# A change to a kernel

A Trainium2 kernel in raw Bass. Each change is traced through the code before it is run; then its result is given, and at the end why.

## The inputs

The reference program's inputs, by name, type and shape:

~~~text
x: float32 [8, 128, 256]
ctx_2048: float32 [8, 128, 256]
mask_BxSxS2_ff0: float32 [8, 128, 128]
mask_BxS2_bk0: bool [8, 128]
g_xattn: float32 [4]
g_ffn: float32 [4]
L0_xattn_ssm_kernel: float32 [16, 256]
L0_xattn_D: float32 [16]
L0_ffn_router_w: float32 [32, 256]
L0_ffn_e_bias: float32 [32]
L0_ffn_W_gate: float32 [32, 256, 128]
L0_ffn_W_up: float32 [32, 256, 128]
L0_ffn_W_down: float32 [32, 128, 256]
L0_ffn_shared_gate: float32 [256, 256]
L0_ffn_shared_up: float32 [256, 256]
L0_ffn_shared_down: float32 [256, 256]
L1_xattn_Wq: float32 [256, 256]
L1_xattn_bq: float32 [256]
L1_xattn_Wkv: float32 [256, 512]
L1_xattn_bkv: float32 [512]
L1_xattn_Wp: float32 [256, 256]
L1_xattn_bp: float32 [256]
L1_ffn_router_w: float32 [16, 256]
L1_ffn_router_bias: float32 [16]
L1_ffn_Wu: float32 [16, 256, 128]
L1_ffn_Wg: float32 [16, 256, 128]
L1_ffn_Wd: float32 [16, 128, 256]
L1_ffn_Su: float32 [1, 256, 256]
L1_ffn_Sg: float32 [1, 256, 256]
L1_ffn_Sd: float32 [1, 256, 256]
L2_xattn_Wq: float32 [256, 256]
L2_xattn_bq: float32 [256]
L2_xattn_Wk: float32 [256, 256]
L2_xattn_bk: float32 [256]
L2_xattn_Wv: float32 [256, 256]
L2_xattn_bv: float32 [256]
L2_ffn_gate_w: float32 [1024, 256]
L2_ffn_gate_b: float32 [1024]
L2_ffn_val_w: float32 [1024, 256]
L2_ffn_val_b: float32 [1024]
L2_ffn_out_w: float32 [256, 1024]
L2_ffn_out_b: float32 [256]
L3_ffn_Wg: float32 [256, 8]
L3_ffn_w1: float32 [8, 256, 1024]
L3_ffn_w2: float32 [8, 1024, 256]
~~~

## The kernel

This version passes the check below. Parts that the changes do not touch are left out, as marked.

~~~python
from contextlib import ExitStack
import concourse.bass as bass
from concourse import mybir
P = 128
NT = 8
T = P * NT
D = 256
DC = D // P
LN_EPS = 1e-5
MAGIC = 12582912.0
F32 = mybir.dt.float32
BF16 = mybir.dt.bfloat16
# ... lines 13 to 22 left out
        self.eng, self.sem, self.n = eng, sem, 0
# ... lines 24 to 31 left out
def build(nc, A, out):
    ctx = ExitStack()
    sems = {}
    def sem(name):
        if name not in sems:
            sems[name] = ctx.enter_context(nc.semaphore(name))
        return sems[name]
    def sb(name, shape, dt=F32):
        return ctx.enter_context(nc.sbuf_tensor(name, shape, dt))
    with ctx:
# ... lines 42 to 45 left out
        xnT = sb("xnT", [P, DC, T])
        ctok = sb("ctok", [P, NT, D])
        cT = sb("cT", [P, DC, T])
# ... lines 49 to 61 left out
        both = sb("both", [P, ARENA + WRING])
# ... lines 63 to 75 left out
            def bf16(self, *shape):
                n = 1
                for s in shape:
                    n *= s
                words = (n + 1) // 2
                v = self.buf[:, self.at:self.at + words].bitcast(BF16)
                self.at += words
                assert self.at <= self.size, self.at
                return shaped(v, shape)
# ... lines 85 to 124 left out
        def ln_scalar(act, k, meanwhile=None):
# ... lines 126 to 129 left out
            if k != 5:
                evacuate_T(act, xnT, sem("xnT_blocks"), sem("xnT_ready"), turned(k))
# ... lines 132 to 153 left out
        cTr = r.f32(DC, T)
# ... lines 155 to 158 left out
        z = r.f32(DC, T)
# ... lines 160 to 236 left out
        def l0x_vector(dve, seq):
            ln_vector(dve, seq, 0)
            dve.wait_ge(sem("xnT_ready"), 4)
            for h in range(H0):
# ... lines 241 to 244 left out
                for c in range(DC):
                    q = xnT[:, c, :].rearrange("p (b s) -> p b s", b=NT)[:, :, h * HD0:(h + 1) * HD0]
# ... lines 247 to 268 left out
        class Moe:
            BIG = 8192.0
            def __init__(self, name, E, K, C, gate, rows_buf, r, stores, earlier=None):
# ... lines 272 to 278 left out
                self.x_dram = nc.dram_tensor(f"{name}_x_dram", [self.slots + K * T, D], F32)
# ... lines 280 to 300 left out
            def sem(self, what):
                return sem(f"moe_{what}")
# ... lines 303 to 313 left out
            def constants(self, pool):
                nc.gpsimd.iota(self.code_base[:], pattern=[[-self.C, self.E]], base=int(self.BIG), channel_multiplier=0,
                               allow_small_or_imprecise_dtypes=True).then_inc(self.sem("consts"), 1)
                nc.gpsimd.iota(self.spare[:], pattern=[[P, NT], [T, self.K]], base=self.slots, channel_multiplier=1,
# ... lines 318 to 416 left out
        class Dense:
            def __init__(self, name, n, gate, w, loaded, hid, scratch, scale=None, earlier=0, ends=False):
                self.name, self.n, self.gate, self.w, self.loaded = name, n, gate, w, loaded
                self.hid, self.scratch, self.scale, self.earlier = hid, scratch, scale, earlier
                self.ends = ends
            def sem(self, what):
                return sem(f"dense_{what}")
# ... lines 424 to 426 left out
            def up_tensor(self, pe, m):
                w = self.w(m)
                self.loaded(pe, m)
                for half in range(2):
# ... lines 431 to 433 left out
                    for j in range(2):
                        for c in range(DC):
                            last = nc.tensor.matmul(bank[2 * half + j][:], w[:, (j * DC + c) * P:(j * DC + c + 1) * P],
                                                    xnT[:, c, half * 512:(half + 1) * 512], start=(c == 0), stop=(c == DC - 1))
# ... lines 438 to 465 left out
            def vector(self, dve, seq):
# ... lines 467 to 474 left out
                def down(m):
                    for v in range(4 * m, 4 * m + 4):
# ... lines 477 to 483 left out
                        if self.scale is None:
# ... lines 485 to 488 left out
                        else:
                            for i in range(2):
                                ins = nc.vector.scalar_tensor_tensor(x[:, t + i, :], bank[4 + v % 4][:, i * D:(i + 1) * D],
                                                                     self.scale(m, t + i), x[:, t + i, :], ALU.mult, ALU.add)
# ... lines 493 to 509 left out
        before = sb("before", [P, P], BF16)
# ... lines 511 to 529 left out
        sh_hid = r.f32(2, T)
# ... lines 531 to 569 left out
        def l0f_tensor(pe):
# ... lines 571 to 573 left out
            for t in range(NT):
                for c in range(DC):
                    last = nc.tensor.matmul(bank[4][:, t * E0:(t + 1) * E0], xnT[:, c, t * P:(t + 1) * P], rw0[:, c, :],
# ... lines 577 to 663 left out
            seq.step(nc.vector.tensor_tensor(moe0.weight, moe0.sel, scores0, ALU.mult))
            seq.step(nc.vector.tensor_reduce(wsum, moe0.weight, AX.X, ALU.add))
            seq.step(nc.vector.tensor_scalar(wsum, wsum, 1e-20, None, ALU.add))
            seq.step(nc.vector.reciprocal(wsum, wsum))
            seq.step(nc.vector.scalar_tensor_tensor(moe0.weight, moe0.weight, 2.5, bcast(wsum, 2, E0), ALU.mult, ALU.mult))
            moe0.slots_vector(dve, seq, bank[5])
            shared0.vector(dve, seq)
            l1x_values_vector(dve, seq)
            seq.step(nc.vector.memset(exp_h, 0.0))
            moe0.wait(dve, "rowsT_ready", (moe0.blocks + 3) // 4 * DC)
            with dve.Fori(0, E0 // RING0) as it:
                def slots(s):
                    nc.vector.tensor_copy(exp_x[:, s % 4], moe0.rowsT[:, :, bass.ds((it * RING0 + s) * C0, C0)]).then_inc(sem("exp_x_ready"), 1)
                slots(0)
                slots(1)
                for s in range(RING0 + 1):
                    e = it * RING0 + s
                    if s + 2 < RING0:
                        slots(s + 2)
                    if s < RING0:
                        dve.wait_ge(sem("block_silu_done"), e + 1)
                        if s >= 2:
                            dve.wait_ge(sem("block_h_turned"), e - 1)
                        nc.vector.tensor_tensor(exp_h[0:C0, s % 2, :], exp_s[0:C0, s % 2, :], bank[s % 2][0:C0, P:2 * P], ALU.mult)\
                          .then_inc(sem("block_h_ready"), 1)
                    if s:
                        dve.wait_ge(sem("block_h_turned"), e)
                        if s >= 3:
                            dve.wait_ge(sem("block_down_done"), e - 2)
                        nc.vector.tensor_copy(exp_hT[:, (s - 1) % 2, :], bank[4 + (s - 1) % 2][:, 0:C0]).then_inc(sem("block_hT_ready"), 1)
            combine0_vector(dve, seq)
        def top_mask(seq, val, top8, rep, n, k, mask):
            for t in range(NT):
                seq.mark(nc.vector.max(top8[:, t, :], val[:, t, 0:n]))
            seq.wait()
            seq.step(nc.vector.memset(top8[:, :, k:8], NONE))
            for t in range(NT):
                seq.mark(nc.vector.match_replace(rep[:, t, :], top8[:, t, :], val[:, t, :], TAKEN))
            seq.wait()
            seq.step(nc.vector.tensor_scalar(mask, rep[:, :, 0:n], TAKEN, None, ALU.is_equal))
        NB3 = 31
        block_no = sb("block_no", [1, NB3])
        H2, HD2 = 16, 16
        ROWS = 64
        wq2 = sb("wq2", [P, DC, D])
        wkv2 = sb("wkv2", [P, DC, 2 * D])
        wp2 = sb("wp2", [P, DC, D])
        bqk2 = sb("bqk2", [P, 2, D])
        bv2 = sb("bv2", [P, DC])
        sv2 = sb("sv2", [P, DC])
        isv2 = sb("isv2", [P, DC])
        r = Region(arena, ARENA)
        kT2 = r.bf16(H2 // 2, T)
        v2 = r.f16(NT * D).rearrange("p (t d) -> p t d", t=NT)
        am2 = r.f32(NT * H2)
        s2 = r.f32(NT * H2)
        is2 = r.f32(NT * H2)
        zs2 = r.f32(H2, NT)
        rz2 = r.f32(H2, NT)
        ns2 = r.f32(H2 * NT)
        bias2 = r.f32(H2 * NT)
        qz2_words = arena[:, r.at:r.at + H2 // 2 * T].rearrange("p (a n) -> p a n", a=2)
        qz2 = r.bf16(2, H2 // 2, T)
        rv = Region(wring, 10 * 1024)
        rv.at = RING0 * 768
        vT2 = rv.f32(DC, T)
        vi2 = rv.bf16(DC, T)
        amk2 = rv.f32(NT * H2)
        sk2 = rv.f32(NT * H2)
        isk2 = rv.f32(NT * H2)
        rv = Region(wring, RING0 * 768)
        kf2 = rv.f32(NT, D)
        ka2 = rv.bf16(NT, H2, ROWS)
        overlay = r.at
        qf2 = r.f32(NT, D)
        qa2 = r.bf16(NT, H2, ROWS)
        r = Region(arena, ARENA)
        r.at = overlay
        SRING2, ESLOTS2, RSLOTS2 = 3, 3, 5
        LAG2, TURN_LAG2, COPY_LAG2, VCOPY_LAG2 = 6, 4, 3, 5
# ... lines 744 to 749 stand in the diff
        def bf(i):
            return bank[i].bitcast(BF16)
        def turned_by_tensor(n):
            return n % 3 == 2
        def copied_by_vector(n):
            return turned_by_tensor(n) and n // 3 % 2 == 1
        def tensor_turns(n):
            return sum(turned_by_tensor(m) for m in range(n))
        def scores_at(n):
            a = 2 * (n % SRING2)
            return psum[:, a * 512:a * 512 + T]
        GH2 = 512 // (NT * HD2)
        def l1x_sync(sp):
            sp.wait_ge(sem("small_consts"), 4)
            for dst, src in ((wq2[:], A["l1_wq"].rearrange("(c p) n -> p c n", p=P)),
                             (wkv2[:], A["l1_wkv"].rearrange("(c p) n -> p c n", p=P)),
                             (wp2[:], A["l1_wp"].rearrange("(c p) n -> p c n", p=P)),
                             (bqk2[:, 0, :], A["l1_bq"].rearrange("(o n) -> o n", o=1).to_broadcast([P, D])),
                             (bqk2[:, 1, :], A["l1_bkv"][0:D].rearrange("(o n) -> o n", o=1).to_broadcast([P, D])),
                             (bv2[:], A["l1_bv"]),
                             (bp2[0:1, :], A["l1_bp"].rearrange("(o n) -> o n", o=1))):
                sp.dma_start(dst, src).then_inc(sem("l1x_loaded"), 16)
        L1X_LOADS = 16 * 7
        def l1x_gpsimd(pool):
            nc.gpsimd.memset(minus_base[:], -HALF_BASE).then_inc(sem("small_consts"), 1)
            nc.gpsimd.memset(identh[:], 0.0).then_inc(sem("small_consts"), 1)
            pool.wait_ge(sem("small_consts"), 8)
            nc.gpsimd.affine_select(out=identh[:], in_=identh[:], compare_op=ALU.not_equal, fill=1.0, base=0,
                                    pattern=[[-1, P]], channel_multiplier=1).then_inc(sem("small_consts"), 1)
            nc.gpsimd.iota(block_no[:], pattern=[[1, NB3]], base=0, channel_multiplier=0,
                           allow_small_or_imprecise_dtypes=True).then_inc(sem("small_consts"), 1)
            moe0.wait(pool, "added", NT * K0)
            nc.gpsimd.memset(qa2.rearrange("p t h r -> p (t h) r")[:, :, 3 * HD2:ROWS], 0.0).then_inc(sem("pads2_ready"), 1)
            pool.wait_ge(sem("pads2_ready"), 1)
            nc.gpsimd.memset(qz2_words[ROWS:P, 0], 0.0).then_inc(sem("pads2_ready"), 1)
            nc.gpsimd.memset(qz2_words[0:ROWS, 1], 0.0).then_inc(sem("pads2_ready"), 1)
            pool.wait_ge(sem("pads2_ready"), 3)
        def l1x_rounds_gpsimd(pool):
            for n in range(H2 * NT):
                pool.wait_ge(sem("e2_ready"), n + 1)
                if n:
                    pool.wait_ge(sem("r2_ready"), n)
                if n >= RSLOTS2:
                    if turned_by_tensor(n - RSLOTS2):
                        pool.wait_ge(sem("rT2_blocks"), tensor_turns(n - RSLOTS2 + 1))
                    else:
                        turned2(pool, n - RSLOTS2)
                nc.gpsimd.tensor_scalar(r2[n % RSLOTS2], e2[:, n % ESLOTS2, :], 255.0, HALF_BASE, ALU.mult, ALU.add).then_inc(sem("r2_ready"), 1)
        def turned2(eng, n):
            if turned_by_tensor(n):
                eng.wait_ge(sem("rT2_copied"), tensor_turns(n + 1))
            else:
                by_dma = sum(not turned_by_tensor(m) for m in range(n % RSLOTS2, n + 1, RSLOTS2))
                eng.wait_ge(sem(f"rT2_ready{n % RSLOTS2}"), 16 * by_dma)
        def l1x_turn_sync(sp, n):
            sp.wait_ge(sem("r2_ready"), n + 1)
            if n >= RSLOTS2:
                sp.wait_ge(sem("values2_done"), n - RSLOTS2 + 1)
            sp.dma_start_transpose(rT2[n % RSLOTS2].rearrange("p (j q) -> p j q", j=NT), r2[n % RSLOTS2])\
              .then_inc(sem(f"rT2_ready{n % RSLOTS2}"), 16)
        def pair_copied(eng, n):
            eng.wait_ge(sem("qkT2_ready"), n + 1)
            if n >= H2 // 2:
                eng.wait_ge(sem("qT2_ready"), n + 1 - H2 // 2)
        def l1x_values_tensor(pe):
            pe.wait_ge(sem("l1x_loaded"), L1X_LOADS)
            for f in range(DC):
                for half in range(2):
                    for c in range(DC):
                        last = nc.tensor.matmul(bank[2 * f + half], wkv2[:, c, D + f * P:D + (f + 1) * P],
                                                cT[:, c, half * 512:(half + 1) * 512], start=(c == 0), stop=(c == DC - 1))
                    last.then_inc(sem("v2_done"), 1)
            pe.wait_ge(sem("vf2_ready"), 4)
        def l1x_tensor(pe):
            def project(first, src, w):
                for t in range(NT):
                    for c in range(DC):
                        last = nc.tensor.matmul(bank[first + t // 2][:, t % 2 * D:(t % 2 + 1) * D], src[:, c, t * P:(t + 1) * P],
                                                w[:, c, :], start=(c == 0), stop=(c == DC - 1))
                    if t % 2:
# ... lines 830 to 843 left out
            project(0, xnT, wq2[:])
# ... lines 845 to 854 left out
            turn_pairs(qa2, range(H2 // 2, H2))
            pe.wait_ge(sem("v2_ready"), 2)
            pe.wait_ge(sem("pads2_ready"), 3)
            pair_copied(pe, H2 - 1)
            def scores(n):
                h, t = n // NT, n % NT
                if n >= SRING2:
                    pe.wait_ge(sem("e2_ready"), n - SRING2 + 1)
                for half in range(2):
                    last = nc.tensor.matmul(bank[2 * (n % SRING2) + half], qz2[:, h % 2, h // 2, t * P:(t + 1) * P],
                                            kT2[:, h // 2, half * 512:(half + 1) * 512], start=True, stop=True)
                last.then_inc(sem("scores2_done"), 1)
            def turn(n):
                pe.wait_ge(sem("r2_ready"), n + 1)
                if tensor_turns(n):
                    pe.wait_ge(sem("rT2_copied"), tensor_turns(n))
                for j in range(NT):
                    last = nc.tensor.transpose(bank[7].bitcast(F16)[:, j * P:(j + 1) * P], r2[n % RSLOTS2][:, j * P:(j + 1) * P], identh[:])
                last.then_inc(sem("rT2_blocks"), 1)
            def values(n):
                h, t = n // NT, n % NT
                g = h // GH2
                turned2(pe, n)
                if t == 0 and h % GH2 == 0 and g:
                    pe.wait_ge(sem("o2_ready"), g)
                dst = bank[6][:, (h % GH2 * NT + t) * HD2:(h % GH2 * NT + t + 1) * HD2]
                for j in range(NT):
                    of_block = v2[:, j, h * HD2:(h + 1) * HD2]
                    nc.tensor.matmul(dst, rT2[n % RSLOTS2][:, j * P:(j + 1) * P], of_block, start=(j == 0), stop=False)
                    last = nc.tensor.matmul(dst, minus_base[:], of_block, start=False, stop=(j == NT - 1))
                last.then_inc(sem("values2_done"), 1)
            U = H2 * NT
            pe.wait_ge(sem("small_consts"), 9)
            for n in range(U + LAG2):
                if n < U:
                    scores(n)
                if TURN_LAG2 <= n < U + TURN_LAG2 and turned_by_tensor(n - TURN_LAG2):
                    turn(n - TURN_LAG2)
                if n >= LAG2:
                    values(n - LAG2)
            pe.wait_ge(sem("o2_ready"), H2 // GH2)
            pe.wait_ge(sem("small_consts"), 6)
            transpose_T(pe, o2, sem("oT2_blocks"))
            pe.wait_ge(sem("oT2_ready"), 4)
            for t in range(NT):
                ps = bank[4 + t // 2][:, t % 2 * D:(t % 2 + 1) * D]
                nc.tensor.matmul(ps, first_row[:], bp2[:], start=True, stop=False)
                for c in range(DC):
                    last = nc.tensor.matmul(ps, oT2[:, c, t * P:(t + 1) * P], wp2[:, c, :], start=False, stop=(c == DC - 1))
                if t % 2:
                    last.then_inc(sem("proj2_done"), 1)
        def l1x_values_scalar(act):
            act.wait_ge(sem("l1x_loaded"), L1X_LOADS)
            for f in range(DC):
                for half in range(2):
                    act.wait_ge(sem("v2_done"), 2 * f + half + 1)
                    nc.scalar.activation(vT2[:, f, half * 512:(half + 1) * 512], bank[2 * f + half], ACT.Identity,
                                         bias=bv2[:, f:f + 1]).then_inc(sem("vf2_ready"), 1)
        def l1x_scalar(act):
            kd = kf2.rearrange("p t (h d) -> p (t h) d", h=H2)
            ka = ka2.rearrange("p t h r -> p (t h) r")
            for i in range(2):
                act.wait_ge(sem("kd2_ready"), i + 1)
                nc.scalar.copy(ka[:, :, i * HD2:(i + 1) * HD2], kd).then_inc(sem("ka2_high"), 1)
            def copy_pairs(numbers):
                for n in numbers:
                    act.wait_ge(sem("qkT2_blocks"), n + 1)
                    if n < H2 // 2:
                        nc.scalar.copy(kT2[:, n, :], bf(4 + n % 4)).then_inc(sem("qkT2_ready"), 1)
                    else:
                        nc.scalar.copy(qz2[0:ROWS, 0, n % 8, :], bf(4 + n % 4)[0:ROWS]).then_inc(sem("qkT2_ready"), 1)
            ln_scalar(act, 2, lambda: copy_pairs(range(4)))
            copy_pairs(range(4, H2 // 2))
            for b in range(2):
                act.wait_ge(sem("v2_blocks"), b + 1)
                nc.scalar.copy(v2[:, 4 * b:4 * b + 4, :].rearrange("p t d -> p (t d)"), bf(b)).then_inc(sem("v2_ready"), 1)
            copy_pairs(range(H2 // 2, H2))
            def exp(n):
                h, t = n // NT, n % NT
                act.wait_ge(sem("bias2_ready"), n + 1)
# ... lines 935 to 941 stand in the diff
                    act.wait_ge(sem("values2_done"), n - RSLOTS2 + 1)
                nc.scalar.copy(rT2[n % RSLOTS2], bank[7].bitcast(F16)).then_inc(sem("rT2_copied"), 1)
            U = H2 * NT
            for n in range(U + COPY_LAG2):
                if n < U:
                    exp(n)
                if n >= COPY_LAG2 and turned_by_tensor(n - COPY_LAG2) and not copied_by_vector(n - COPY_LAG2):
                    copy_T(n - COPY_LAG2)
            for half in range(2):
                for c in range(DC):
                    act.wait_ge(sem("oT2_blocks"), 2 * half + c + 1)
                    nc.scalar.activation(oT2[:, c, half * 512:(half + 1) * 512], bank[2 * half + c], ACT.Copy,
                                         scale=sv2[:, c:c + 1]).then_inc(sem("oT2_ready"), 1)
        def l1x_values_vector(dve, seq):
            dve.wait_ge(sem("vf2_ready"), 4)
            seq.step(nc.vector.tensor_reduce(sv2[:], vT2, AX.X, ALU.max, apply_absolute_value=True))
            seq.step(nc.vector.tensor_scalar(sv2[:], sv2[:], 1.0 / 127.0, 1e-8, ALU.mult, ALU.max))
            seq.step(nc.vector.reciprocal(isv2[:], sv2[:]))
            for c in range(DC):
                seq.mark(nc.vector.tensor_scalar(vT2[:, c, :], vT2[:, c, :], isv2[:, c:c + 1], MAGIC, ALU.mult, ALU.add))
            seq.wait()
            nc.vector.tensor_scalar(vi2, vT2, MAGIC, None, ALU.subtract).then_inc(sem("vi2_ready"), 1)
        def take2(dve, seq, j, dst, first, n, banks=4):
            for b in range(banks):
                dve.wait_ge(sem("qk2_done"), n + b + 1)
                seq.mark(nc.vector.tensor_tensor(dst[:, 2 * b:2 * b + 2, :], bank[first + b].rearrange("p (a d) -> p a d", a=2),
                                                 bcast(bqk2[:, j, :], 1, 2), ALU.add))
            seq.wait()
            nc.vector.engine_nop().then_inc(sem("qkf2_ready"), banks)
        def steps2(seq, src, am, s, inv, scale):
            seq.step(nc.vector.tensor_reduce(am, src.rearrange("p t (h d) -> p (t h) d", h=H2), AX.X, ALU.max, apply_absolute_value=True))
            seq.step(nc.vector.tensor_scalar(s, am, scale / 127.0, 1e-8, ALU.mult, ALU.max))
            seq.step(nc.vector.reciprocal(inv, s))
            if scale != 1.0:
                seq.step(nc.vector.tensor_scalar(inv, inv, scale, None, ALU.mult))
        def times2(src, by):
            v3 = src.rearrange("p t (h d) -> p (t h) d", h=H2)
            return nc.vector.tensor_tensor(v3, v3, bcast(by, 2, HD2), ALU.mult)
        def round2(src):
            flat = src.rearrange("p t d -> p (t d)")
            return nc.vector.tensor_scalar(flat, flat, MAGIC, MAGIC, ALU.add, ALU.subtract)
        def combine0_vector(dve, seq):
            k3 = kf2.rearrange("p t (h d) -> p (t h) d", h=H2)
            ka = ka2.rearrange("p t h r -> p (t h) r")
            def part(i):
                dve.wait_ge(sem("ka2_high"), i + 1)
                dve.wait_ge(sem("kd2_ready"), i + 1)
                return nc.vector.tensor_tensor(k3 if i == 0 else ka[:, :, 2 * HD2:3 * HD2], k3,
                                               ka[:, :, i * HD2:(i + 1) * HD2], ALU.subtract)
            meanwhile = (
                (2, lambda: seq.mark(nc.vector.memset(ka[:, :, 3 * HD2:ROWS], 0.0))),
                (4, lambda: take2(dve, seq, 1, kf2, 4, 0)),
                (8, lambda: steps2(seq, kf2, amk2, sk2, isk2, 1.0)),
                (13, lambda: seq.step(times2(kf2, isk2))),
                (16, lambda: seq.step(round2(kf2))),
                (19, lambda: times2(kf2, sk2).then_inc(sem("kd2_ready"), 1)),
                (24, lambda: part(0).then_inc(sem("kd2_ready"), 1)),
                (29, lambda: part(1).then_inc(sem("ka2_ready"), 1)))
            done = 0
            for n, step in meanwhile:
                moe0.combine_vector(dve, done, n, seq)
                step()
                done = n
            moe0.combine_vector(dve, done, seq=seq)
        def l1x_vector(dve, seq):
            ln_vector(dve, seq, 2)
            for half in range(2):
                four, some = slice(4 * half, 4 * half + 4), slice(4 * half * H2, (4 * half + 4) * H2)
                qf = qf2[:, four, :]
                take2(dve, seq, 0, qf, 2 * half, 4 + 2 * half, 2)
                steps2(seq, qf, am2[:, some], s2[:, some], is2[:, some], HD2 ** -0.5)
                seq.mark(nc.vector.tensor_scalar(ns2[:, some], s2[:, some], -1.0, None, ALU.mult))
                seq.step(times2(qf, is2[:, some]))
                seq.step(round2(qf))
                nc.vector.tensor_copy(qa2[:, four, :, 0:3 * HD2].rearrange("p t h (a d) -> p (t h) a d", a=3),
                                      bcast(qf.rearrange("p t (h d) -> p (t h) d", h=H2), 2, 3)).then_inc(sem("qa2_ready"), 1)
            for n in range(H2):
                if n >= H2 // 2:
                    dve.wait_ge(sem("qkT2_blocks"), n + 1)
                    nc.vector.tensor_copy(qz2[ROWS:P, 1, n % 8, :], bf(4 + n % 4)[ROWS:P]).then_inc(sem("qT2_ready"), 1)
# ... lines 1022 to 1028 stand in the diff
                some = slice(g * GH2, (g + 1) * GH2)
                seq.step(nc.vector.tensor_scalar(zs2[:, some, :], zs2[:, some, :], 255.0, None, ALU.mult))
                seq.step(nc.vector.reciprocal(rz2[:, some, :], zs2[:, some, :]))
                dve.wait_ge(sem("values2_done"), GH2 * NT * (g + 1))
                nc.vector.tensor_tensor(
                    o2.rearrange("p t (h d) -> p h t d", d=HD2)[:, g * GH2:(g + 1) * GH2],
                    bank[6].rearrange("p (h t d) -> p h t d", h=GH2, t=NT),
                    bcast(rz2[:, g * GH2:(g + 1) * GH2, :], 3, HD2), ALU.mult).then_inc(sem("o2_ready"), 1)
            def copy_T(n):
                dve.wait_ge(sem("rT2_blocks"), tensor_turns(n + 1))
                if n >= RSLOTS2:
                    dve.wait_ge(sem("values2_done"), n - RSLOTS2 + 1)
                nc.vector.tensor_copy(rT2[n % RSLOTS2], bank[7].bitcast(F16)).then_inc(sem("rT2_copied"), 1)
            pair_copied(dve, H2 - 1)
            dve.wait_ge(sem("vi2_ready"), 1)
            U = H2 * NT
            for n in range(U):
                past = n - LAG2 - 1
                if past > 0 and past % (GH2 * NT) == 0:
                    scale_out(past // (GH2 * NT) - 1)
                top(n)
                if n >= VCOPY_LAG2 and copied_by_vector(n - VCOPY_LAG2):
                    copy_T(n - VCOPY_LAG2)
            for n in range(U - VCOPY_LAG2, U):
                if copied_by_vector(n):
                    copy_T(n)
            scale_out(H2 // GH2 - 1)
            for b in range(4):
                if b:
                    seq.wait()
                    tile_stats(seq, (2 * b - 2, 2 * b - 1))
                dve.wait_ge(sem("proj2_done"), b + 1)
                seq.mark(nc.vector.scalar_tensor_tensor(x[:, 2 * b:2 * b + 2, :].rearrange("p a d -> p (a d)"), bank[4 + b],
                                                        tg[:, 1:2], x[:, 2 * b:2 * b + 2, :].rearrange("p a d -> p (a d)"),
                                                        ALU.mult, ALU.add))
            seq.wait()
            tile_stats(seq, (NT - 2, NT - 1))
        def small_softmax_vector(dve, seq, n, E, ps, shifted, probs, mx, total):
            dve.wait_ge(sem("router_logits"), n)
            lg = ps[:, 0:NT * E].rearrange("p (t e) -> p t e", t=NT)
            seq.step(nc.vector.tensor_reduce(mx, lg, AX.X, ALU.max))
            nc.vector.tensor_tensor(shifted, lg, bcast(mx, 2, E), ALU.subtract).then_inc(sem("router_shifted"), 1)
            dve.wait_ge(sem("router_exp"), n)
            seq.step(nc.vector.tensor_reduce(total, probs, AX.X, ALU.add))
            seq.step(nc.vector.reciprocal(total, total))
            seq.step(nc.vector.tensor_tensor(probs, probs, bcast(total, 2, E), ALU.mult))
        def small_softmax_scalar(act, n, shifted, probs):
            act.wait_ge(sem("router_shifted"), n)
            nc.scalar.activation(probs, shifted, ACT.Exp).then_inc(sem("router_exp"), 1)
        def router_tensor(pe, E, w, ps):
            for t in range(NT):
                for c in range(DC):
                    last = nc.tensor.matmul(ps[:, t * E:(t + 1) * E], xnT[:, c, t * P:(t + 1) * P], w[:, c, :],
                                            start=(c == 0), stop=(c == DC - 1))
            last.then_inc(sem("router_logits"), 1)
        E3, K3, WN3 = 16, 2, 768
        rw3 = sb("rw3", [P, DC, E3])
        rbias3 = sb("rbias3", [P, E3])
        W3_AT = ARENA + 13 * WN3 - E3 * WN3
        w3 = both[:, W3_AT:W3_AT + E3 * WN3]
        r = Region(arena, W3_AT)
        rows3 = r.f32(NB3, D)
        at = r.at
        y3 = r.f32(NB3, D)
        hid3 = arena[:, at:at + 2 * T].rearrange("p (m n) -> p m n", m=2)
        scr3 = arena[:, at + 2 * T:at + 2 * T + 1024].rearrange("p (m n) -> p m n", m=2)
        probs3 = r.f32(NT, E3)
        shifted3 = r.f32(NT, E3)
        mx3 = r.f32(NT)
        total3 = r.f32(NT)
        val3 = r.f32(NT, E3 + 8)
        top3 = r.f32(NT, 8)
        rep3 = r.f32(NT, E3 + 8)
        sel3 = r.f32(NT, E3)
        selb3 = r.bf16(NT, E3)
        weight3 = r.f32(NT, E3)
        code3 = r.f32(NT, E3)
        code3_8 = r.f32(NT, 8)
        kcode3 = r.f32(NT, K3)
        match3 = r.f32(NT, K3, E3)
# ... lines 1109 to 1129 left out
            def sem(self, what):
                return sem(f"moe_{what}")
# ... lines 1132 to 1349 left out
        qT4 = r.f32(DC, T)
        kT4 = r.f32(DC, T)
# ... lines 1352 to 1359 left out
        class Attention:
            def __init__(self, name, gate, q, k, v, earlier):
                self.name, self.gate, self.q, self.k, self.v, self.earlier = name, gate, q, k, v, earlier
            def sem(self, what):
                return sem(f"attn_{what}")
# ... lines 1365 to 1383 left out
            def scalar(self, act):
                for b in range(NT):
                    self.wait(act, "nmax_ready", b // 4 + 1)
                    nc.scalar.activation(p4[:, b, :], s4[:, b, :], ACT.Exp, bias=nmax4[:, b:b + 1],
                                         accum_out=sum4[:, b:b + 1]).then_inc(self.sem("p_ready"), 1)
# ... lines 1389 to 1415 left out
        attn6 = Attention("attn6", 3, xnT[:], cT[:], ctok[:], 1)
# ... lines 1417 to 1428 left out
        def l2x_tensor(pe):
# ... lines 1430 to 1432 left out
            for j in range(2):
                for f in range(DC):
                    for half in range(2):
                        for c in range(DC):
                            last = nc.tensor.matmul(bank[4 * j + 2 * f + half], wx4[:, j, c, f * P:(f + 1) * P],
                                                    xnT[:, c, half * 512:(half + 1) * 512], start=(c == 0), stop=(c == DC - 1))
                        last.then_inc(sem("qk4_done"), 1)
            for t in range(NT):
# ... lines 1441 to 1444 left out
                for c in range(DC):
                    last = nc.tensor.matmul(ps, xnT[:, c, t * P:(t + 1) * P], wx4[:, 2, c, :], start=False, stop=(c == DC - 1))
# ... lines 1447 to 1479 left out
        xqT5 = r.bf16(DC, T)
# ... lines 1481 to 1486 left out
        invT5 = r.bf16(T)
# ... lines 1488 to 1530 left out
        def wabs_scalar(act):
            for j in range(3):
# ... lines 1533 to 1535 left out
                nc.scalar.activation(wjunk5, w5[:, j, :], ACT.Abs, accum_out=wabs5[:, j:j + 1]).then_inc(sem("wabs_done"), 1)
# ... lines 1537 to 1602 left out
        def l2f_scalar(act):
# ... lines 1604 to 1609 left out
            for t in range(NT + 2):
                if t < NT:
# ... lines 1612 to 1614 left out
                    nc.scalar.activation(g5[:, t % 2, :], psum[:, 0:HID], ACT.Silu, scale=sx5[:, 0, t:t + 1]).then_inc(sem("silu5_ready"), 1)
# ... lines 1616 to 1869 left out
def kernel(**inputs):
# ... lines 1871 to 1873 left out
    def tr(name):
        return np.ascontiguousarray(np.asarray(inputs[name]).T)
    def same(name):
        return np.ascontiguousarray(inputs[name])
    def columns(b):
        return np.ascontiguousarray(b.reshape(-1, P).T)
# ... lines 1880 to 1917 left out
~~~

## The check

Each version is built for the chip and then run in the instruction-level simulator with its race detector on. The run must end, and the outputs must be finite and agree with the reference within bounds. A version can fail by a data race, a semaphore race, a deadlock, NaN or inf, wrong values, a read of memory that it has not written, or a refusal by the build. The simulator fills memory that was never written with NaN and refuses most reads of bytes that still belong to an earlier tile.

## Change 1, to the kernel above

~~~diff
--- before.py
+++ after.py
@@ -744,6 +744,7 @@
         HALF_BASE = 1024.0
         e2 = r.f32(ESLOTS2, T)
         r2 = [r.f16(T) for _ in range(RSLOTS2)]
+        scaled2 = r.bf16(T)
         rT2 = [r.f16(T) for _ in range(RSLOTS2)]
         o2 = xn[:]
         oT2 = Region(arena, ARENA).f32(DC, T)
@@ -935,7 +936,7 @@
                 if n >= ESLOTS2:
                     act.wait_ge(sem("r2_ready"), n - ESLOTS2 + 1)
                 nc.scalar.activation(e2[:, n % ESLOTS2, :], scores_at(n), ACT.Exp, bias=bias2[:, n:n + 1],
-                                     scale=-1.0, accum_out=zs2[:, h, t:t + 1]).then_inc(sem("e2_ready"), 1)
+                                     scale=s2[:, t * H2 + h:t * H2 + h + 1], accum_out=zs2[:, h, t:t + 1]).then_inc(sem("e2_ready"), 1)
             def copy_T(n):
                 act.wait_ge(sem("rT2_blocks"), tensor_turns(n + 1))
                 if n >= RSLOTS2:
@@ -1022,7 +1023,7 @@
             def top(n):
                 h, t = n // NT, n % NT
                 dve.wait_ge(sem("scores2_done"), n + 1)
-                nc.vector.tensor_scalar(scores_at(n), scores_at(n), ns2[:, t * H2 + h:t * H2 + h + 1], None,
+                nc.vector.tensor_scalar(scaled2, scores_at(n), ns2[:, t * H2 + h:t * H2 + h + 1], None,
                                         ALU.mult, ALU.min, accum_out=bias2[:, n:n + 1]).then_inc(sem("bias2_ready"), 1)
             def scale_out(g):
                 dve.wait_ge(sem("e2_ready"), GH2 * NT * (g + 1))
~~~

### Trace

1. Hunks in order.
 - Hunk 1 adds `scaled2 = r.bf16(T)`, one 1024-element bf16 buffer in the arena between `r2` and `rT2`, and so moves `rT2` up by 512 words.
 - Hunk 2 changes the scale of ScalarE's `exp(n)` from `-1.0` to the column `s2[:, t*H2+h]`.
 - Hunk 3 changes the output of VectorE's `top(n)` from `scores_at(n)` in PSUM to `scaled2`. The accumulator stays `bias2[:, n:n + 1]`.

2. Space and overlay. `kT2` takes 4096 words, `v2` 1024, `am2`/`s2`/`is2` 384, `zs2`/`rz2` 256, `ns2`/`bias2` 256 and `qz2` 8192, so `overlay` is 14208. Then `e2` takes 3072 and `r2` 2560, putting `scaled2` at 19840 to 20352. `rT2` ends at 22912. ARENA's value is left out, so the total cannot be compared and no refusal is inferred.

3. Does `scaled2` cover live bytes? `qf2` takes 14208 to 16256 and `qa2` 16256 to 20352, so `scaled2` lies over the tail of `qa2`. The last readers of `qa2` are the PE turns in `turn_pairs`. VectorE runs `pair_copied(dve, H2 - 1)` before its loop, which waits for `qkT2_ready` at 16. ScalarE raises that after `act.wait_ge(sem("qkT2_blocks"), n + 1)` with n = 15, so those turns are done. GpSimd's pad memsets precede the PE's wait on `pads2_ready` at 3, ahead of the first score. The overlay closes.

4. Arithmetic. Before, PSUM held -s·score, `bias2` its minimum, and exp took s·score + bias. Now exp reads the raw score with scale s, and `bias2` is still min(-s·score). `ns2` is `s2` times -1.0 under the same (t, h) column, so t = 3, h = 5 gives column 53 in both. If bf16 output rounding reached the accumulator, the shift would enter `e2` and `zs2` alike. Values stay close.

5. Who orders `s2` before ScalarE reads it? `steps2` writes it under `seq.step`, before `top(0)` on the same queue, and `exp(n)` waits on `bias2_ready` at n + 1. Nothing printed rewrites `s2`; `oT2` covers words 0 to 2048, inside `kT2`. A `[P,1]` fp32 scale is a legal pointer operand for ACTIVATE.

6. PSUM. VectorE now only reads the two banks, and ScalarE reads them after `bias2_ready`. `scores(n)` waits for `e2_ready` at n - 2, so exp(n-3), and with it top(n-3), is over. No bank is shared at one time. The bf16 output goes to SBUF, so the 4-byte rule for PSUM writes does not apply, and the accumulator column is fp32.

7. Is the single `scaled2` ordered between trips? Every `top(n)` writes the same 2 KiB per partition.
 - top(0) waits `scores2_done` at 1, top(1) at 2. PE issues scores 0, 1 and 2 with no `e2_ready` wait, because `n >= SRING2` is false, so top(1)'s wait proves nothing about top(0).
 - At n = 50, `scores2_done` at 51 implies `e2_ready` at 48, hence exp(47) and top(47). top(48) and top(49) are not covered.
 - At n = 127 the wait proves top(124) only.
 - `copy_T` and `scale_out` intervene on some trips, but not between 0 and 1.
 The old output rotated over three bank pairs, and that chain covered exactly n - 3.

8. Does VectorE's queue close it alone? The Trainium skill says VectorE is a strict FIFO and that a held-up next operation starts after the pipe empties. It also says this is not a data-visibility fence, and that an instruction not held starts earlier. It measures the failure for a read after a write; for two writes it states no guarantee. No one reads `scaled2`, so the values cannot go wrong. Whether the detector objects is the open point.

9. Printed code leans one way. In `top_mask`, `seq.wait()` stands between the `max` writes of `top8` and `memset(top8[:, :, k:8], NONE)`, which only overwrites; that wait serves only a write after a write on VectorE. The `wjunk5` loop reuses a junk output on ScalarE, but its waits are left out. Against this, `bias2_ready` rises on consecutive VectorE instructions with no self-wait, so completion in order is relied on there.

10. Weighing. Values, overlay, PSUM and `s2` all close. The one access without a closing line is the write of `scaled2` by top(1) while top(0) is ordered only by the queue, met on the first two trips. The forecast is a data race on `scaled2`, with a pass as the main alternative should the detector accept queue order for two writes.

Verdict before the run: it fails with a data race (chance of passing: 40 in 100).

### Result

The version failed with a data race.

~~~text
RaceCondition: Single-core race (core 0)
WRITE(both) without proper synchronization with prior op WRITE(both) which is DVE instruction #410, but this WRITE is only synchronized with DVE instructions through #409.
Prior Instruction I-9364 : DVE TensorScalarPtr wait:S[scores2_done]>=1 out=[dt.bfloat16@both_set+39680:[[71680, 128], [1, 1024]], dt.float32@both_set+5888:[[35840, 128], [1, 1]]] in=[dt.float32@psum_set:[[4096, 128], [1, 1024]], dt.float32@both_set+5760:[[35840, 128], [1, 1]]] op0=AluOpType.mult reverse0=False op1=AluOpType.min reverse1=False apply_transpose=False is_tensor_scalar_addr=False is_scalar_tensor_tensor=False is_tensor_tensor_scan=False negate_second_output=False  update:S[bias2_ready]++1
Current Instruction I-9366 : DVE TensorScalarPtr wait:S[scores2_done]>=2 out=[dt.bfloat16@both_set+39680:[[71680, 128], [1, 1024]], dt.float32@both_set+5889:[[35840, 128], [1, 1]]] in=[dt.float32@psum_set+1024:[[4096, 128], [1, 1024]], dt.float32@both_set+5776:[[35840, 128], [1, 1]]] op0=AluOpType.mult reverse0=False op1=AluOpType.min reverse1=False apply_transpose=False is_tensor_scalar_addr=False is_scalar_tensor_tensor=False is_tensor_tensor_scan=False negate_second_output=False  update:S[bias2_ready]++1
~~~

## Trying a fix

Step 7 found this fault. I-9364 is top(0), I-9366 top(1); both write `scaled2` (bf16 offset 39680, word 19840), and `scores2_done` at 2 covers VectorE only through #409, not #410. The repair must make top(n) wait for the end of top(n-1), which `bias2_ready` at n marks.

~~~diff
--- before.py
+++ after.py
@@ -1023,4 +1023,6 @@
             def top(n):
                 h, t = n // NT, n % NT
+                if n:
+                    dve.wait_ge(sem("bias2_ready"), n)
                 dve.wait_ge(sem("scores2_done"), n + 1)
                 nc.vector.tensor_scalar(scaled2, scores_at(n), ns2[:, t * H2 + h:t * H2 + h + 1], None,
~~~

Before top(n) exactly n increments of `bias2_ready` have been issued, all by earlier trips on the same queue, so the wait cannot deadlock, and it orders both writes of `scaled2`. No space is added. What remains is the shifted `rT2`, whose new last 512 words may meet a left-out early load, and a bfloat16-rounded minimum in `bias2` that could move quantised weights. Both look small, so a pass is likely. Chance of passing: 84 in 100.

The patched version passed the check.

The pass confirms that `bias2_ready` at n orders each rewrite of `scaled2`; no chip run was made. The patch cures the fault and keeps the change whole, but `top(n)` can no longer begin before `top(n-1)` completes. The cause's "must make top(n) wait for the end of top(n-1)" holds for this single buffer; the earlier rotating output needed only n - 3. The shifted `rT2` met no objection. Nothing printed reads `scaled2`, so the wait changes no value; it gives the pair of writes the order that the checker asks for. Three slots taken as `n % SRING2` would instead be ordered by the old chain; that was not run, and whether the arena has room rests on the left-out value of ARENA.

## Why change 1 failed

The checker does not accept VectorE's queue order for these two overlapping writes: the message asks for synchronization with the prior instruction itself.

The earlier kernel wrote `scores_at(n)`, which rotates over three bank pairs. Reuse there followed the chain `bias2_ready`, `exp(n-3)`, `e2_ready`, `scores(n)`, `scores2_done`.

No printed line reads `scaled2`, so by the code only the checker objects. Chip behaviour is not run.

The trace in hindsight. The forecast was right. Step 7 decided it: `top(1)`'s wait "proves nothing about top(0)".

The overlay sum in step 2 is confirmed by the message's offsets for `scaled2` and `bias2`. The result settles step 8's open point: the checker does not take DVE queue order for two overlapping writes.

Step 3 leaned on `turn_pairs`, and step 9 on the `seq` helper, whose bodies are left out. The failing run stops at this race, so it does not itself prove steps 3 to 6. The patched version keeps the buffer's place, the new `scale=s2[...]` column and the read-only PSUM use, and the check found no fault in them.

To carry over. When a VectorE output that rotated over several slots is moved to a single scratch buffer, look for a semaphore wait that proves the previous write complete, even if nobody reads the scratch; this checker does not accept queue order for that pair.
